# A change to a kernel

A Trainium2 kernel in raw Bass. Each change is traced through the code before it is run; then its result is given, and at the end why.

## The inputs

From the reference program:

~~~python
kernel_name = 'mk_lm_tower_d1_tok_ids256_r4_a9478b'
~~~

The reference program's inputs, by name, type and shape:

~~~text
x: int32 [128, 128]
L0_tok_emb_table: float32 [25001, 64]
L0_tok_geo_table: float32 [25001, 64]
L0_tok_visit_table: float32 [25001, 24]
L0_tok_w_item: float32 [64, 64]
L0_tok_b_item: float32 [64]
L0_tok_w_geo: float32 [64, 64]
L0_tok_b_geo: float32 [64]
L0_tok_w_visit: float32 [24, 64]
L0_tok_b_visit: float32 [64]
L0_tok_w_fuse: float32 [192, 64]
L0_tok_b_fuse: float32 [64]
L0_tok_ln_gamma: float32 [64]
L0_tok_ln_beta: float32 [64]
L0_attn_Wq: float32 [64, 64]
L0_attn_bq: float32 [64]
L0_attn_Wk: float32 [64, 64]
L0_attn_bk: float32 [64]
L0_attn_Wv: float32 [64, 64]
L0_attn_bv: float32 [64]
L0_attn_Wo: float32 [64, 64]
L0_attn_bo: float32 [64]
L0_ffn_attention_mask: float32 [8, 1, 1, 1024]
L0_ffn_wr: float32 [64, 1]
L0_ffn_br: float32 [1]
L0_ffn_w1: float32 [64, 256]
L0_ffn_b1: float32 [256]
L0_ffn_w2: float32 [256, 64]
L0_ffn_b2: float32 [64]
~~~

## The kernel

This version passes the check below. Parts that the changes do not touch are left out, as marked.

~~~python
from contextlib import ExitStack
import concourse.bass as bass
from concourse import mybir
F32 = mybir.dt.float32
F32R = mybir.dt.float32r
BF16 = mybir.dt.bfloat16
I32 = mybir.dt.int32
ALU = mybir.AluOpType
ACT = mybir.ActivationFunctionType
AX = mybir.AxisListType.X
P = 128
D = 64
VD = 24
FEAT = 2 * D + VD
HEADS = 4
HD = D // HEADS
HID = 4 * D
GB = 4
NG = P // GB
GT = GB * P
KEEP = P // 2 - 1
LN_EPS = 1e-5
SCALE = HD ** -0.5
LOWEST = -3.0e38
FIRST = 4
TAIL = P - GB * 4
PARTS = ((0, TAIL), (TAIL, P))
DVE_SUMS = ((0, 16), (16, 8), (24, 16), (40, 8), (48, 8), (56, 8), (TAIL, 8), (P - GB, GB))
POOL_SUMS = ((64, 8), (72, 8), (80, 8), (88, 8), (96, 8), (104, 8), (TAIL + 8, 4))
ACT_SCALES = (2, 5)
STORES = "DPDDPDDPPPDPDPD"
SPLIT_ROUNDS = 4
_COLS = [
    ("w_q", P), ("w_k", P), ("w_v", D), ("w_1", HID),
    ("w_ig", P), ("w_vi", 2 * P), ("w_fe", P), ("w_fo", P), ("w_fv", P), ("w_2", 2 * D),
    ("w_o", D), ("ident", P),
    ("gamma", D), ("beta", D), ("bv", D), ("b2", D), ("wr", D), ("br", 1),
    ("b_ig", 1), ("b_vi", 1), ("b_fu", 1), ("b_q", 1), ("b_k", 1), ("b_1", 2), ("lo_row", 1),
]
COL, _at = {}, 0
for _n, _c in _COLS:
    COL[_n] = (_at, _at + _c)
    _at += _c
PACKED = _at
SPLIT = COL["w_1"][1]
def build(nc, ids, table, packed, out):
    with ExitStack() as ctx:
        def sb(name, shape, dt=F32):
            return ctx.enter_context(nc.sbuf_tensor(name, shape, dt))
        def sem(name):
            return ctx.enter_context(nc.semaphore(name))
        wt = sb("wt", [P, PACKED])
        w = {n: wt[:, a:b] for n, (a, b) in COL.items()}
        w_hi = sb("w_hi", [P, SPLIT], F32R)
        w_lo = sb("w_lo", [P, SPLIT], F32R)
        hi = {n: w_hi[:, COL[n][0]:COL[n][1]] for n in ("w_q", "w_k", "w_v", "w_1")}
        lo = {n: w_lo[:, COL[n][0]:COL[n][1]] for n in ("w_q", "w_k", "w_v", "w_1")}
        wo_part = sb("wo_part", [P, 3, D], BF16)
        wo_rest = sb("wo_rest", [P, 2, D])
        ident = w["ident"]
        ident_bf = sb("ident_bf", [P, P], BF16)
        ones_r = sb("ones_r", [P, P], F32R)
        g_tenth = sb("g_tenth", [P, D])
        b_tenth = sb("b_tenth", [P, D])
        bq_lo = sb("bq_lo", [P, 1])
        ids_sb = sb("ids_sb", [P, P], I32)
        idx_all = sb("idx_all", [P, P], I32)
        valid = sb("valid", [P, P])
        R = sb("R", [P, P, D])
        Y = sb("Y", [P, P, D])
        W = sb("W", [P, P])
        idx = [sb(f"idx{p}", [P, GB], I32) for p in range(2)]
        G = [sb(f"G{p}", [P, GB, FEAT]) for p in range(2)]
        gv = sb("gv", [P, GB, VD])
        ig_in = sb("ig_in", [P, GT])
        vi_in = sb("vi_in", [P, P])
        cat = sb("cat", [P, GT])
        catv = sb("catv", [P, 2 * P])
        fused = sb("fused", [P, 2 * P])
# ... lines 80 to 87 left out
        x2s = sb("x2s", [P, GB, 2, D], F32R)
        x2t = sb("x2t", [P, GT], F32R)
        q_mask = sb("q_mask", [P, GT])
        q_s = sb("q_s", [P, GT], F32R)
        q_bd = [sb(f"q_bd{p}", [P, GB, 2, 2, P], F32R) for p in range(2)]
        k_pair = [sb(f"k_pair{p}", [P, 2, GT], F32R) for p in range(2)]
        k_bd = sb("k_bd", [P, GB, HEADS, P], F32R)
        k_hi = [sb(f"k_hi{p}", [P, GT], F32R) for p in range(2)]
        k_lo = [sb(f"k_lo{p}", [P, GT], F32R) for p in range(2)]
        V = [sb(f"V{p}", [P, GB, HEADS, HD + 1]) for p in range(2)]
        neg_max = sb("neg_max", [P, P])
        max_t = sb("max_t", [GB * HEADS, P], F32R)
        max_row = sb("max_row", [P, GB, HEADS * P], F32R)
        prob = sb("prob", [P, GB, HEADS, P])
        rsum = sb("rsum", [P, GB, HEADS])
        o = sb("o", [P, GB, P], BF16)
        o_t = sb("o_t", [P, GT], BF16)
# ... lines 105 to 113 left out
        equal = sb("equal", [P, P])
        order = sb("order", [P, P])
        room = sb("room", [P, 1])
        coef_t = sb("coef_t", [P, P])
        coef = sb("coef", [P, P])
        bank = [ctx.enter_context(nc.psum_tensor(f"bank{n}", [P, 512], F32)) for n in range(8)]
        ids_in = sem("ids_in")
        consts_in = sem("consts_in")
        consts_ready = sem("consts_ready")
        zeros_ready = sem("zeros_ready")
        bd_zeros_ready = sem("bd_zeros_ready")
        ids_ready = sem("ids_ready")
        gathered = [sem(f"gathered{p}") for p in range(2)]
        k_pair_in = [sem(f"k_pair_in{p}") for p in range(2)]
        q_bd_in = [sem(f"q_bd_in{p}") for p in range(2)]
        S = {n: sem(n) for n in (
            "idx_ready", "gv_ready", "gt_ready", "vt_ready", "gt_out", "vt_out", "ig_ready", "vi_ready",
            "cat_ready", "catv_ready", "fu_ready", "fused_ready", "ft_ready",
            "st1_ready", "mv1_ready", "rs1_ready", "rm1_ready", "t1_ready",
            "u0_ready", "u_ready", "h1_ready", "st2_ready", "mv2_ready", "rs2_ready", "x2_ready",
            "x2h_ready", "x2s_ready", "xt_ready", "x2t_ready", "q_ready", "k_ready", "v_ready",
            "qm_ready", "qs_ready", "kh_ready", "kl_ready", "v_out", "q_bd_in", "k_bd_in",
            "s_ready", "max_ready", "mt_ready", "max_t_ready", "max_row_in", "st_ready",
            "prob_ready", "pv_ready", "rsum_ready", "o_ready", "ot_ready", "o_t_ready", "wo_ready",
            "h2_ready", "st3_ready", "mv3_ready", "rs3_ready", "x3_ready", "x3h_ready",
            "x3s_ready", "xw_ready", "w_ready", "r_ready", "x3t_ready", "x3t_out", "f1_ready",
            "hid_ready", "f2_ready", "y_ready",
        )}
        wT_ready, topk_step, coefT_ready, cT_ready, coef_ready = (
            sem(n) for n in ("wT_ready", "topk_step", "coefT_ready", "cT_ready", "coef_ready"))
        scaled, summed, pool_scaled, pool_summed = (
            sem(n) for n in ("scaled", "summed", "pool_scaled", "pool_summed"))
        act_scaled = sem("act_scaled")
        stored = sem("stored")
        passed = sem("passed")
        def wait(eng, name, per, g, k=None, alone=False):
            k = per if k is None else k
            if type(g) is int:
                if g < 0:
                    return
                if g >= NG:
                    g, k = NG - 1, per
            eng.wait_ge(S[name], g * per + k)
            if alone and type(g) is not int:
                eng.sem_inc(passed, 1)
        def on(g):
            return type(g) is not int or 0 <= g < NG
        def of(tile, g):
            return tile[:, bass.ds(g * GB, GB)]
        def pipeline(eng, step, ahead=2):
            turns = (NG - ahead - FIRST) // 2
            for i in range(-2, FIRST):
                step(i, i % 2, i // 2)
            with eng.Fori(0, turns) as t:
                for odd in range(2):
                    step(t * 2 + (FIRST + odd), odd, t + FIRST // 2)
            for i in range(FIRST + 2 * turns, NG + 2):
                step(i, i % 2, i // 2)
        def late(i):
            return type(i) is int and i >= NG
        def ffn_bank(d, n):
            return bank[2 - n] if late(d + 1) else bank[7 - n]
        def wo_bank(e):
            return bank[3] if late(e + 1) else bank[6]
        block = ctx.enter_context(nc.Block())
        @block.sync
        def _(sp):
# ... lines 181 to 184 left out
            def step(i, odd, half):
                b, c = i + 1, i
                if on(c):
                    wait(sp, "max_t_ready", 1, c)
                    wait(sp, "st_ready", GB, c - 1)
                    sp.dma_start(max_row[0:1, :, :].rearrange("p b (h q) -> p (b h) q", h=HEADS
                                                              ).bitcast(F32),
                                 max_t[:, :].bitcast(F32)).then_inc(S["max_row_in"], 16)
                if on(b):
                    wait(sp, "kh_ready", 1, b)
                    wait(sp, "s_ready", GB, b - 1)
                    for h in range(HEADS):
                        rows = slice(32 * h, 32 * h + 32)
                        sp.dma_start(k_bd[rows, :, h, :].bitcast(F32),
                                     k_hi[1 - odd][rows, :].rearrange("p (b k) -> p b k", b=GB
                                                                      ).bitcast(F32)
                                     ).then_inc(S["k_bd_in"], 16)
                    wait(sp, "st_ready", GB, b - 2)
                    for pair in range(2):
                        rows = slice(64 * pair, 64 * pair + 64)
                        sp.dma_start(k_pair[1 - odd][0:64, pair, :].bitcast(F32),
                                     k_hi[1 - odd][rows, :].bitcast(F32)
                                     ).then_inc(k_pair_in[1 - odd], 16)
                    wait(sp, "qs_ready", 1, b)
                    for h in range(HEADS):
                        rows = slice(32 * h, 32 * h + 32)
                        for part in range(2):
                            at = 64 * part + 32 * (h % 2)
                            sp.dma_start(q_bd[1 - odd][at:at + 32, :, h // 2, h % 2, :].bitcast(F32),
                                         q_s[rows, :].rearrange("p (b q) -> p b q", b=GB
                                                                ).bitcast(F32)
                                         ).then_inc(q_bd_in[1 - odd], 16)
                    wait(sp, "kl_ready", 1, b)
                    for pair in range(2):
                        rows = slice(64 * pair, 64 * pair + 64)
# ... lines 220 to 223 left out
            def store(first, count):
                sp.dma_start(out[first:first + count, :, :].rearrange("b t d -> t b d"),
                             R[:, first:first + count, :]).then_inc(stored, 16)
# ... lines 227 to 238 left out
        def _(pool):
            def fetch(g, par):
                pool.tensor_copy(idx[par][:, :], of(idx_all, g)).then_inc(S["idx_ready"], 1)
                wait(pool, "idx_ready", 1, g, alone=True)
                wait(pool, "gt_ready", 1, g - 2, alone=True)
                wait(pool, "gv_ready", 1, g - 2, alone=True)
                wait(pool, "u_ready", 1, g - 2, alone=True)
                for b in range(GB):
                    pool.indirect_dma_start(
                        G[par][:, b, :], None, table,
                        bass.IndirectOffsetOnAxis(ap=idx[par][:, b:b + 1], axis=0),
                    ).then_inc(gathered[par], 16)
            def rstd(mv, rs, src, dst, g):
                wait(pool, src, 1, g, alone=True)
                pool.tensor_scalar(rs[:, :], mv[:, :, 1], LN_EPS, None, ALU.add
                                   ).then_inc(S[dst], 1)
                wait(pool, dst, 2, g, 1, alone=True)
                pool.tensor_tensor(rs[:, :], rs[:, :], minus_half[:, :], ALU.pow
                                   ).then_inc(S[dst], 1)
            def visit(g, par, g_half):
                pool.wait_ge(gathered[par], g_half * 64 + 64)
                wait(pool, "vt_ready", 1, g - 1, alone=True)
                pool.tensor_copy(gv[:, :, :], G[par][:, :, 2 * D:FEAT]).then_inc(S["gv_ready"], 1)
# ... lines 262 to 274 left out
            def add_routed(n):
                first, count = POOL_SUMS[n]
                part = slice(first, first + count)
                pool.tensor_tensor(Y[:, part, :], Y[:, part, :],
                                   coef[:, part].unsqueeze(2).to_broadcast([P, count, D]),
                                   ALU.mult).then_inc(pool_scaled, 1)
                pool.wait_ge(pool_scaled, n + 1)
                pool.tensor_tensor(R[:, part, :], R[:, part, :], Y[:, part, :], ALU.add
                                   ).then_inc(pool_summed, 1)
# ... lines 284 to 321 left out
            pool.wait_ge(coef_ready, 2)
            wait(pool, "y_ready", 1, NG - 2)
            add_routed(len(POOL_SUMS) - 1)
        @block.scalar
        def _(act):
            def scale_routed(n):
                act.wait_ge(coef_ready, 1)
                wait(act, "y_ready", 1, TAIL // GB - 1)
                first, count = DVE_SUMS[n]
                for q in range(first, first + count):
                    last = act.activation(Y[:, q, :], Y[:, q, :], ACT.Copy, scale=coef[:, q:q + 1])
                last.then_inc(act_scaled, 1)
            act.wait_ge(consts_ready, 1)
            act.wait_ge(zeros_ready, 3)
            def attention_out(e):
                wait(act, "ot_ready", 1, e)
                wait(act, "wo_ready", 1, e - 1)
                act.activation(o_t[:, :], bank[5][:, 0:GT // 2].bitcast(BF16), ACT.Copy
                               ).then_inc(S["o_t_ready"], 1)
            def step(i, odd, half):
# ... lines 342 to 359 left out
                if on(b):
                    wait(act, "xt_ready", 1, b)
                    wait(act, "v_ready", 1, b - 1)
                    act.activation(x2t[:, :], bank[4][:, :], ACT.Copy).then_inc(S["x2t_ready"], 1)
                if on(c):
                    wait(act, "mt_ready", 1, c)
                    wait(act, "max_row_in", 16, c - 1)
                    act.activation(max_t[:, :], bank[0][0:GB * HEADS, 0:P], ACT.Copy
                                   ).then_inc(S["max_t_ready"], 1)
                if on(b):
                    wait(act, "q_ready", 1, b)
                    wait(act, "qs_ready", 1, b - 1)
                    act.activation(q_mask[:, :].bitcast(F32R), bank[4][:, :], ACT.Identity,
                                   bias=bq_lo[:, :], scale=w["lo_row"]).then_inc(S["qm_ready"], 1)
                if late(i):
                    scale_routed(ACT_SCALES[i - NG])
                if on(d):
                    wait(act, "x3t_ready", 1, d)
# ... lines 378 to 381 left out
                if on(b):
                    wait(act, "k_ready", 1, b)
                    if on(b - 2):
                        act.wait_ge(k_pair_in[1 - odd], (half + odd) * 64)
                    wait(act, "k_bd_in", 64, b - 2)
                    act.activation(k_hi[1 - odd][:, :], bank[3][:, :], ACT.Identity,
                                   bias=w["b_k"]).then_inc(S["kh_ready"], 1)
                if on(d):
                    wait(act, "f2_ready", 1, d - 1)
# ... lines 391 to 393 left out
                                       bias=w["b_1"][:, m:m + 1]).then_inc(S["hid_ready"], 1)
                for s in range(GB):
                    if on(c):
                        wait(act, "pv_ready", 1, c - 1)
                        wait(act, "st_ready", GB, c, s + 1)
                        act.activation(prob[:, s, :, :].rearrange("p h q -> p (h q)"),
                                       bank[s][:, :], ACT.Exp, scale=SCALE
                                       ).then_inc(S["prob_ready"], 1)
                    if s == 0 and on(e) and not late(i):
                        attention_out(e)
            pipeline(act, step)
        @block.vector
        def _(dve):
            dve.wait_ge(ids_in, 16)
            dve.tensor_scalar(idx_all[:, :], ids_sb[:, :], 0, 25000, ALU.max, ALU.min
                              ).then_inc(ids_ready, 1)
            dve.tensor_scalar(valid[:, :], ids_sb[:, :], 0, None, ALU.not_equal
                              ).then_inc(ids_ready, 1)
            dve.memset(ones_r[:, :].bitcast(F32), 1.0)
            dve.wait_ge(consts_in, 16)
            dve.tensor_copy(w_hi[:, :], wt[:, 0:SPLIT])
            dve.tensor_copy(wo_part[:, 0, :], w["w_o"])
            dve.tensor_copy(ident_bf[:, :], ident)
            dve.tensor_scalar(g_tenth[:, :], w["gamma"], 0.1, None, ALU.mult)
            dve.tensor_scalar(b_tenth[:, :], w["beta"], 0.1, None, ALU.mult)
            dve.tensor_tensor(bq_lo[:, :], w["b_q"], w["lo_row"], ALU.mult).then_inc(topk_step, 1)
            dve.wait_ge(topk_step, 1)
            dve.tensor_tensor(w_lo[:, :], wt[:, 0:SPLIT], w_hi[:, :].bitcast(F32), ALU.subtract)
            dve.tensor_tensor(wo_rest[:, 0, :], w["w_o"], wo_part[:, 0, :], ALU.subtract
                              ).then_inc(topk_step, 1)
            dve.wait_ge(topk_step, 2)
            dve.tensor_copy(wo_part[:, 1, :], wo_rest[:, 0, :]).then_inc(topk_step, 1)
            dve.wait_ge(topk_step, 3)
            dve.tensor_tensor(wo_rest[:, 1, :], wo_rest[:, 0, :], wo_part[:, 1, :], ALU.subtract
                              ).then_inc(topk_step, 1)
            dve.wait_ge(topk_step, 4)
            dve.tensor_copy(wo_part[:, 2, :], wo_rest[:, 1, :]).then_inc(consts_ready, 1)
            for tile in q_bd:
                dve.memset(tile[:, :, :, :, :].bitcast(F32), 0.0)
            last = dve.memset(k_bd[:, :, :, :].bitcast(F32), 0.0)
            last.then_inc(bd_zeros_ready, 1)
            setup_steps = 4
            dve.wait_ge(consts_ready, 1)
            dve.wait_ge(zeros_ready, 3)
            def stats(src, st, done, g):
                for b in range(GB):
                    last = dve.bn_stats(st[:, b, :], src(b))
                last.then_inc(S[done], 1)
            def moments(st, mv, st_done, mv_done, g):
                wait(dve, st_done, 1, g, alone=True)
                for b in range(GB):
                    last = dve.bn_aggr(mv[:, b, :], st[:, b, :])
                last.then_inc(S[mv_done], 1)
            def normalize(dst, src, mv, rs, done, g):
                for b in range(GB):
                    last = dve.tensor_scalar(dst[:, b, :], src(b), mv[:, b, 0:1], rs[:, b:b + 1],
                                             ALU.subtract, ALU.mult)
                last.then_inc(S[done], 1)
            def split_hi(dst, src, done):
                dve.tensor_copy(dst[:, :, 0, :], src[:, :, :]).then_inc(S[done], 1)
            def split_lo(dst, src, hi_done, done, g):
                wait(dve, hi_done, 1, g)
                dve.tensor_tensor(dst[:, :, 1, :], src[:, :, :], dst[:, :, 0, :].bitcast(F32),
                                  ALU.subtract).then_inc(S[done], 1)
            def kept(g):
                return lambda s: R[:, bass.ds(g * GB + s, 1), :].rearrange("p b d -> p (b d)")
            ft = bank[5][:, 0:GB * D].rearrange("p (b d) -> p b d", b=GB)
            n = [setup_steps]
            def done(ins):
                n[0] += 1
                ins.then_inc(topk_step, 1)
                dve.wait_ge(topk_step, n[0])
            def take_weights(part):
                rows = slice(0, PARTS[part][1] - PARTS[part][0])
                dve.wait_ge(wT_ready, part + 1)
                done(dve.tensor_scalar(wt_rank[rows, :], bank[4 * (1 - part)][rows, 0:P],
                                       w["br"][rows, :], None, ALU.add))
            def rounds(part, r0, r1):
                rows = slice(0, PARTS[part][1] - PARTS[part][0])
                for r in range(r0, r1):
                    src = left if r else wt_rank
                    done(dve.max(top[rows, :], src[rows, :]))
                    done(dve.match_replace(left[rows, :], top[rows, :], src[rows, :], LOWEST))
            def select(part):
                rows = slice(0, PARTS[part][1] - PARTS[part][0])
                done(dve.max(top[rows, :], left[rows, :]))
                least = top[rows, KEEP % 8 - 1:KEEP % 8]
                dve.tensor_scalar(over[rows, :], wt_rank[rows, :], least, None, ALU.is_gt)
                done(dve.tensor_scalar(equal[rows, :], wt_rank[rows, :], least, None,
                                       ALU.is_equal))
                dve.tensor_reduce(room[rows, :], over[rows, :], AX, ALU.add, negate=True)
                done(dve.tensor_tensor_scan(order[rows, :], ones_r[rows, :].bitcast(F32),
                                            equal[rows, :], 0.0, ALU.mult, ALU.add))
                done(dve.tensor_scalar(room[rows, :], room[rows, :], float(KEEP), None, ALU.add))
                done(dve.scalar_tensor_tensor(order[rows, :], order[rows, :], room[rows, :],
                                              equal[rows, :], ALU.is_le, ALU.mult))
                done(dve.tensor_tensor(order[rows, :], order[rows, :], over[rows, :], ALU.add))
                dve.tensor_tensor(coef_t[rows, :], order[rows, :], wt_rank[rows, :], ALU.mult
                                  ).then_inc(coefT_ready, 1)
            def take_coef(part):
                dve.wait_ge(cT_ready, part + 1)
                first, end = PARTS[part]
                dve.tensor_copy(coef[:, first:end], bank[4][:, 0:end - first]
                                ).then_inc(coef_ready, 1)
                dve.wait_ge(coef_ready, part + 1)
            def add_routed(n):
                first, count = DVE_SUMS[n]
                part = slice(first, first + count)
                if n in ACT_SCALES:
                    dve.wait_ge(act_scaled, ACT_SCALES.index(n) + 1)
                else:
                    dve.tensor_tensor(Y[:, part, :], Y[:, part, :],
                                      coef[:, part].unsqueeze(2).to_broadcast([P, count, D]),
                                      ALU.mult).then_inc(scaled, 1)
                    dve.wait_ge(scaled, n + 1 - sum(m < n for m in ACT_SCALES))
                dve.tensor_tensor(R[:, part, :], R[:, part, :], Y[:, part, :], ALU.add
                                  ).then_inc(summed, 1)
            def ffn_out(d):
                wait(dve, "f2_ready", 1, d)
                dve.tensor_tensor(
                    of(Y, d), ffn_bank(d, 0)[:, 0:GB * D].rearrange("p (b d) -> p b d", b=GB),
                    w["b2"].unsqueeze(1).to_broadcast([P, GB, D]), ALU.add
                ).then_inc(S["y_ready"], 1)
            def maxima(c, seqs):
                for s in seqs:
                    wait(dve, "s_ready", GB, c, s + 1)
                    dve.tensor_reduce(neg_max[:, HEADS * s:HEADS * s + HEADS],
                                      bank[s][:, :].rearrange("p (h k) -> p h k", h=HEADS),
                                      AX, ALU.max, negate=True).then_inc(S["max_ready"], 1)
            def step(i, odd, half):
                a, b, c, e, d = i + 2, i + 1, i, i - 1, i - 2
                if on(d):
                    wait(dve, "wo_ready", 1, d)
                    dve.tensor_tensor(of(R, d), of(R, d),
                                      wo_bank(d)[:, 0:GB * D].rearrange("p (b d) -> p b d", b=GB),
                                      ALU.add).then_inc(S["h2_ready"], 1)
                if on(b):
                    moments(st2, mv2, "st2_ready", "mv2_ready", b)
# ... lines 532 to 538 left out
                if on(c):
                    maxima(c, (1,))
                if type(i) is int and i == NG - 2:
                    take_weights(0)
                if on(b):
# ... lines 544 to 551 left out
                if late(i):
                    add_routed(1 if i == NG else 4)
                if on(d):
                    wait(dve, "rs3_ready", 2, d)
# ... lines 556 to 561 left out
                if on(e):
                    pv = bank[5][:, 0:GB * HEADS * (HD + 1)].rearrange(
                        "p (b h d) -> p b h d", b=GB, h=HEADS)
                    wait(dve, "pv_ready", 1, e)
                    dve.reciprocal(rsum[:, :, :], pv[:, :, :, HD]).then_inc(S["rsum_ready"], 1)
                    wait(dve, "rsum_ready", 1, e)
                    wait(dve, "ot_ready", 1, e - 1)
                    dve.tensor_tensor(
                        o[:, :, 0:D].rearrange("p b (h d) -> p b h d", h=HEADS), pv[:, :, :, 0:HD],
                        rsum[:, :, :].unsqueeze(3).to_broadcast([P, GB, HEADS, HD]), ALU.mult
                    ).then_inc(S["o_ready"], 1)
                if on(b):
                    wait(dve, "qm_ready", 1, b)
                    if on(c):
                        dve.wait_ge(q_bd_in[odd], half * 128 + 128)
                    wait(dve, "s_ready", GB, b - 1)
                    dve.scalar_tensor_tensor(q_s[:, :], bank[4][:, :], w["b_q"], q_mask[:, :],
                                             ALU.add, ALU.subtract).then_inc(S["qs_ready"], 1)
                if on(a):
                    wait(dve, "ft_ready", 1, a, alone=True)
                    stats(lambda s: ft[:, s, :], st1, "st1_ready", a)
                if on(b):
                    wait(dve, "kh_ready", 1, b)
                    if on(b - 2):
                        dve.wait_ge(k_pair_in[1 - odd], (half + odd) * 64)
                    dve.scalar_tensor_tensor(k_lo[1 - odd][:, :], bank[3][:, :], w["b_k"],
                                             k_hi[1 - odd][:, :].bitcast(F32),
                                             ALU.add, ALU.subtract).then_inc(S["kl_ready"], 1)
                if on(a):
                    moments(st1, mv1, "st1_ready", "mv1_ready", a)
                    wait(dve, "mv1_ready", 1, a)
                    for s in range(GB):
                        last = dve.scalar_tensor_tensor(t1[:, s, :], ft[:, s, :], mv1[:, s, 0:1],
                                                        g_tenth[:, :], ALU.subtract, ALU.mult)
                    last.then_inc(S["t1_ready"], 1)
                if on(b):
                    wait(dve, "v_ready", 1, b)
                    wait(dve, "pv_ready", 1, b - 2)
                    dve.tensor_tensor(
                        V[1 - odd][:, :, :, 0:HD],
                        bank[4][:, 0:GB * D].rearrange("p (b h d) -> p b h d", b=GB, h=HEADS),
                        w["bv"].rearrange("p (h d) -> p h d", h=HEADS).unsqueeze(1).to_broadcast(
                            [P, GB, HEADS, HD]), ALU.add).then_inc(S["v_out"], 1)
                if on(d):
                    wait(dve, "xw_ready", 1, d)
                    dve.tensor_reduce(of(W, d), xw[:, :, :], AX, ALU.add
                                      ).then_inc(S["w_ready"], 1)
                if on(a):
                    wait(dve, "t1_ready", 1, a)
                    wait(dve, "u_ready", 1, a)
                    wait(dve, "rm1_ready", 1, a)
                    for s in range(GB):
                        last = dve.scalar_tensor_tensor(kept(a)(s), t1[:, s, :], rs1[:, s:s + 1],
                                                        u[:, s, :], ALU.mult, ALU.add)
                    last.then_inc(S["h1_ready"], 1)
                if on(a):
                    wait(dve, "h1_ready", 1, a, alone=True)
                    stats(kept(a), st2, "st2_ready", a)
                if type(i) is int and i == NG - 2:
                    rounds(0, 0, SPLIT_ROUNDS)
                if type(i) is int and i == NG - 1:
                    rounds(0, SPLIT_ROUNDS, KEEP // 8)
                    select(0)
                if type(i) is int and i == NG - 1:
                    take_coef(0)
                    wait(dve, "r_ready", 1, TAIL // GB - 1)
                    add_routed(0)
                if on(d) and not late(i):
                    ffn_out(d)
                if type(i) is int and i == NG:
                    add_routed(2)
                    add_routed(3)
# ... lines 634 to 636 left out
            select(1)
            ffn_out(NG - 2)
            add_routed(5)
            take_coef(1)
            wait(dve, "r_ready", 1, NG - 1)
            add_routed(6)
            ffn_out(NG - 1)
            wait(dve, "y_ready", 1, NG - 1)
            add_routed(7)
        @block.tensor
        def _(pe):
            pe.wait_ge(consts_ready, 1)
            pe.wait_ge(zeros_ready, 3)
            mm = nc.tensor.matmul
            def attention_t(e):
                wait(pe, "o_ready", 1, e)
                wait(pe, "t1_ready", 1, e + 3)
                for s in range(GB):
                    last = mm(bank[5][:, s * P // 2:(s + 1) * P // 2].bitcast(BF16),
                              o[:, s, :], ident_bf[:, :], start=True, stop=True,
                              is_transpose=True)
                last.then_inc(S["ot_ready"], 1)
            def project(e):
                wait(pe, "o_t_ready", 1, e)
                if late(e + 1):
                    wait(pe, "prob_ready", GB, e)
                else:
                    wait(pe, "hid_ready", 2, e - 1)
                for s in range(GB):
                    for n in range(3):
                        last = mm(wo_bank(e)[:, s * D:(s + 1) * D],
                                  o_t[0:D + 1, s * P:(s + 1) * P], wo_part[0:D + 1, n, :],
                                  start=(n == 0), stop=(n == 2))
                last.then_inc(S["wo_ready"], 1)
            def ffn_second(d):
                wait(pe, "hid_ready", 2, d)
                for s in range(GB):
                    for m in range(2):
                        last = mm(ffn_bank(d, 0)[:, s * D:(s + 1) * D],
                                  hid[:, m, s * P:(s + 1) * P], w["w_2"][:, m * D:(m + 1) * D], start=(m == 0), stop=(m == 1))
                last.then_inc(S["f2_ready"], 1)
            def weights_t(part):
                first, end = PARTS[part]
                wait(pe, "w_ready", 1, end // GB - 1)
                mm(bank[4 * (1 - part)][0:end - first, 0:P], W[:, first:end], ident,
                   start=True, stop=True, is_transpose=True).then_inc(wT_ready, 1)
            def coefficients(part):
                rows = slice(0, PARTS[part][1] - PARTS[part][0])
                pe.wait_ge(coefT_ready, part + 1)
                mm(bank[4][:, rows], coef_t[rows, :], ident[rows, rows],
                   start=True, stop=True, is_transpose=True).then_inc(cT_ready, 1)
            def values(e, odd, seqs):
                for s in seqs:
                    for h in range(HEADS):
                        at = (s * HEADS + h) * (HD + 1)
                        last = mm(bank[5][:, at:at + HD + 1], prob[:, s, h, :],
                                  V[1 - odd][:, s, h, :], start=True, stop=True)
                return last
            def scores_t(c, odd, seqs):
                for s in seqs:
                    tok = slice(s * P, (s + 1) * P)
                    mm(bank[s][:, :], ones_r[:, :], max_row[:, s, :], start=True, stop=False)
                    for pair in range(2):
                        last = mm(bank[s][:, pair * 2 * P:(pair + 1) * 2 * P],
                                  k_pair[odd][:, pair, tok],
                                  q_bd[odd][:, s, pair, :, :].rearrange("p h q -> p (h q)"),
                                  start=False, stop=(pair == 1))
                    last.then_inc(S["st_ready"], 1)
            def step(i, odd, half):
                a, b, c, e, d = i + 2, i + 1, i, i - 1, i - 2
                if type(i) is int and i == NG - 2:
                    weights_t(0)
                if type(i) is int and i == NG + 1:
                    weights_t(1)
                if on(a):
                    pe.wait_ge(gathered[odd], (half + 1) * 64 + 64)
                    wait(pe, "v_out", 1, a - 2)
                    for s in range(GB):
                        last = mm(bank[4][:, s * P:(s + 1) * P], G[odd][:, s, 0:2 * D], ident,
                                  start=True, stop=True, is_transpose=True)
                    last.then_inc(S["gt_ready"], 1)
                if on(a):
                    wait(pe, "gv_ready", 1, a)
                    wait(pe, "t1_ready", 1, a - 1)
                    wait(pe, "o_t_ready", 1, a - 4)
                    mm(bank[5][0:GB * VD, 0:P], gv[:, :, :].rearrange("p b d -> p (b d)"), ident,
                       start=True, stop=True, is_transpose=True).then_inc(S["vt_ready"], 1)
                if on(c):
                    wait(pe, "k_bd_in", 64, c)
                    wait(pe, "qs_ready", 1, c)
                    for s in range(GB):
                        wait(pe, "prob_ready", GB, c - 1, s + 1)
                        mm(bank[s][:, :], q_s[:, s * P:(s + 1) * P],
                           k_bd[:, s, :, :].rearrange("p h k -> p (h k)"), start=True, stop=True
                           ).then_inc(S["s_ready"], 1)
                if on(a):
                    wait(pe, "gt_out", 1, a)
                    wait(pe, "h2_ready", 1, a - 4)
                    mm(bank[6][:, :], w["w_ig"], ig_in[:, :], start=True, stop=True
                       ).then_inc(S["ig_ready"], 1)
                if on(e):
                    wait(pe, "prob_ready", GB, e)
                    wait(pe, "v_out", 1, e)
                    wait(pe, "vt_out", 1, e + 3)
                    values(e, odd, (0,))
                if on(a):
                    wait(pe, "vt_out", 1, a)
                    wait(pe, "y_ready", 1, a - 5)
                    for n in range(2):
                        last = mm(bank[7][:, n * P:(n + 1) * P],
                                  w["w_vi"][0:GB * VD, n * P:(n + 1) * P], vi_in[0:GB * VD, :],
                                  start=True, stop=True)
                    last.then_inc(S["vi_ready"], 1)
                if on(e):
                    values(e, odd, (1,))
                if on(a):
                    wait(pe, "catv_ready", 1, a)
                    mm(bank[6][:, 0:2 * P], w["w_fv"], catv[:, :], start=True, stop=False)
                    for n, wf in enumerate(("w_fe", "w_fo")):
                        last = mm(bank[6][:, 0:2 * P], w[wf],
                                  cat[:, :].rearrange("p (r s q) -> p s r q", r=2, s=2)[:, n],
                                  start=False, stop=(n == 1))
                    last.then_inc(S["fu_ready"], 1)
                if on(b):
                    wait(pe, "x2s_ready", 1, b)
                    wait(pe, "gt_out", 1, b + 1)
                    for s in range(GB):
                        last = mm(bank[4][:, s * P:(s + 1) * P],
                                  x2s[:, s, :, :].rearrange("p k d -> p (k d)").bitcast(F32),
                                  ident, start=True, stop=True, is_transpose=True)
                    last.then_inc(S["xt_ready"], 1)
                if on(e):
                    values(e, odd, (2,))
                if on(c):
                    wait(pe, "max_ready", GB, c)
                    mm(bank[0][:, 0:P], neg_max[:, :], ident, start=True, stop=True,
                       is_transpose=True).then_inc(S["mt_ready"], 1)
                if on(e):
                    values(e, odd, (3,)).then_inc(S["pv_ready"], 1)
                if on(b):
                    wait(pe, "x2t_ready", 1, b)
                    mm(bank[4][:, :], hi["w_q"], x2t[:, :], start=True, stop=False)
                    mm(bank[4][:, :], lo["w_q"], x2t[:, :], start=False, stop=True
                       ).then_inc(S["q_ready"], 1)
                if on(d):
                    wait(pe, "x3s_ready", 1, d)
                    wait(pe, "catv_ready", 1, d + 4)
                    for s in range(GB):
                        last = mm(ffn_bank(d, 0)[:, s * P:(s + 1) * P],
                                  x3s[:, s, :, :].rearrange("p k d -> p (k d)").bitcast(F32),
                                  ident, start=True, stop=True, is_transpose=True)
                    last.then_inc(S["x3t_ready"], 1)
                if on(b):
                    wait(pe, "max_ready", GB, b - 1)
                    mm(bank[3][:, :], hi["w_k"], x2t[:, :], start=True, stop=False)
                    mm(bank[3][:, :], lo["w_k"], x2t[:, :], start=False, stop=True
                       ).then_inc(S["k_ready"], 1)
                if on(e) and late(i):
                    attention_t(e)
                    project(e)
                if type(i) is int and i == NG + 1:
                    ffn_second(NG - 2)
                if on(a):
                    wait(pe, "fused_ready", 1, a)
                    wait(pe, "o_ready", 1, a - 3)
                    for n in range(2):
                        last = mm(bank[5][:, n * P:(n + 1) * P], fused[:, n * P:(n + 1) * P],
                                  ident, start=True, stop=True, is_transpose=True)
                    last.then_inc(S["ft_ready"], 1)
                if on(d):
                    wait(pe, "x3t_out", 1, d)
                    wait(pe, "fused_ready", 1, d + 4)
                    for m in range(2):
                        cols = slice(m * P, (m + 1) * P)
                        mm(ffn_bank(d, m)[:, :], hi["w_1"][:, cols], x3t[:, :],
                           start=True, stop=False)
                        mm(ffn_bank(d, m)[:, :], lo["w_1"][:, cols], x3t[:, :],
                           start=False, stop=True
                           ).then_inc(S["f1_ready"], 1)
                if on(c):
                    wait(pe, "max_row_in", 16, c)
                    pe.wait_ge(q_bd_in[odd], half * 128 + 128)
                    pe.wait_ge(k_pair_in[odd], half * 64 + 64)
                    scores_t(c, odd, (0,))
                if on(b):
                    wait(pe, "qs_ready", 1, b)
                    for s in range(GB):
                        xs = x2t[:, s * P:(s + 1) * P]
                        mm(bank[4][:, s * D:(s + 1) * D], xs, hi["w_v"], start=True, stop=False)
                        last = mm(bank[4][:, s * D:(s + 1) * D], xs, lo["w_v"],
                                  start=False, stop=True)
                    last.then_inc(S["v_ready"], 1)
                if on(c):
                    scores_t(c, odd, (1, 2))
                    if type(c) is int and c == NG - 1:
                        coefficients(0)
                    wait(pe, "kl_ready", 1, c + 1)
                    scores_t(c, odd, (3,))
                if on(e) and not late(i):
                    attention_t(e)
                if on(d) and not late(i):
                    ffn_second(d)
                if on(e) and not late(i):
                    project(e)
            pipeline(pe, step)
            coefficients(1)
            ffn_second(NG - 1)
def kernel(x, L0_tok_emb_table, L0_tok_geo_table, L0_tok_visit_table, L0_tok_w_item,
           L0_tok_b_item, L0_tok_w_geo, L0_tok_b_geo, L0_tok_w_visit, L0_tok_b_visit,
           L0_tok_w_fuse, L0_tok_b_fuse, L0_tok_ln_gamma, L0_tok_ln_beta, L0_attn_Wq, L0_attn_bq,
           L0_attn_Wk, L0_attn_bk, L0_attn_Wv, L0_attn_bv, L0_attn_Wo, L0_attn_bo,
           L0_ffn_attention_mask, L0_ffn_wr, L0_ffn_br, L0_ffn_w1, L0_ffn_b1, L0_ffn_w2,
# ... lines 849 to 851 left out
    from concourse.bass_utils import run_bass_kernel_spmd
    c = {n: np.zeros((P, b - a), np.float32) for n, (a, b) in COL.items()}
    def per_head(wt):
        wt = wt.reshape(wt.shape[0], HEADS, 1, HD)
        return np.broadcast_to(wt, (wt.shape[0], HEADS, 2, HD)).reshape(wt.shape[0], P)
    for n, src in (("w_q", L0_attn_Wq), ("w_k", L0_attn_Wk)):
        c[n][:D] = c[n][D:] = per_head(np.asarray(src).T)
    c["w_v"][:D] = c["w_v"][D:] = np.asarray(L0_attn_Wv).T
    c["w_1"][:D] = c["w_1"][D:] = np.asarray(L0_ffn_w1)
    c["w_ig"][:D, :D] = np.asarray(L0_tok_w_item)
    c["w_ig"][D:, D:] = np.asarray(L0_tok_w_geo)
# ... lines 863 to 879 left out
    c["b_1"][:, 0], c["b_1"][:, 1] = np.asarray(L0_ffn_b1)[:P], np.asarray(L0_ffn_b1)[P:]
    c["lo_row"][:, 0] = np.arange(P) // HD % 2
    arrays = {
        "ids": np.ascontiguousarray(np.asarray(x).T),
# ... lines 884 to 886 left out
    }
    nc = bacc.Bacc("TRN2", target_bir_lowering=False, num_devices=1)
    args = [nc.dram_tensor(n, a.shape, mybir.dt.from_np(a.dtype), kind="ExternalInput").ap()
            for n, a in arrays.items()]
    out = nc.dram_tensor("out", (P, P, D), F32, kind="ExternalOutput").ap()
# ... lines 892 to 895 left out
~~~

## The check

Each version is built for the chip and then run in the instruction-level simulator with its race detector on. The run must end, and the outputs must be finite and agree with the reference within bounds. A version can fail by a data race, a semaphore race, a deadlock, NaN or inf, wrong values, a read of memory that it has not written, or a refusal by the build. The simulator fills memory that was never written with NaN and refuses most reads of bytes that still belong to an earlier tile.

## Change 1, to the kernel above

~~~diff
--- before.py
+++ after.py
@@ -55,6 +55,7 @@
         w_lo = sb("w_lo", [P, SPLIT], F32R)
         hi = {n: w_hi[:, COL[n][0]:COL[n][1]] for n in ("w_q", "w_k", "w_v", "w_1")}
         lo = {n: w_lo[:, COL[n][0]:COL[n][1]] for n in ("w_q", "w_k", "w_v", "w_1")}
+        v_parts = sb("v_parts", [P, 2, D], F32R)
         wo_part = sb("wo_part", [P, 3, D], BF16)
         wo_rest = sb("wo_rest", [P, 2, D])
         ident = w["ident"]
@@ -132,7 +133,7 @@
             "st1_ready", "mv1_ready", "rs1_ready", "rm1_ready", "t1_ready",
             "u0_ready", "u_ready", "h1_ready", "st2_ready", "mv2_ready", "rs2_ready", "x2_ready",
             "x2h_ready", "x2s_ready", "xt_ready", "x2t_ready", "q_ready", "k_ready", "v_ready",
-            "qm_ready", "qs_ready", "kh_ready", "kl_ready", "v_out", "q_bd_in", "k_bd_in",
+            "qm_ready", "qs_ready", "kh_ready", "kl_ready", "v_lo_ready", "v_out", "k_bd_in",
             "s_ready", "max_ready", "mt_ready", "max_t_ready", "max_row_in", "st_ready",
             "prob_ready", "pv_ready", "rsum_ready", "o_ready", "ot_ready", "o_t_ready", "wo_ready",
             "h2_ready", "st3_ready", "mv3_ready", "rs3_ready", "x3_ready", "x3h_ready",
@@ -412,6 +413,7 @@
             dve.memset(ones_r[:, :].bitcast(F32), 1.0)
             dve.wait_ge(consts_in, 16)
             dve.tensor_copy(w_hi[:, :], wt[:, 0:SPLIT])
+            dve.tensor_copy(v_parts[:, 0, :], w["w_v"])
             dve.tensor_copy(wo_part[:, 0, :], w["w_o"])
             dve.tensor_copy(ident_bf[:, :], ident)
             dve.tensor_scalar(g_tenth[:, :], w["gamma"], 0.1, None, ALU.mult)
@@ -419,6 +421,8 @@
             dve.tensor_tensor(bq_lo[:, :], w["b_q"], w["lo_row"], ALU.mult).then_inc(topk_step, 1)
             dve.wait_ge(topk_step, 1)
             dve.tensor_tensor(w_lo[:, :], wt[:, 0:SPLIT], w_hi[:, :].bitcast(F32), ALU.subtract)
+            dve.tensor_tensor(v_parts[:, 1, :], w["w_v"], v_parts[:, 0, :].bitcast(F32),
+                              ALU.subtract)
             dve.tensor_tensor(wo_rest[:, 0, :], w["w_o"], wo_part[:, 0, :], ALU.subtract
                               ).then_inc(topk_step, 1)
             dve.wait_ge(topk_step, 2)
@@ -597,15 +601,20 @@
                 if on(b):
                     wait(dve, "v_ready", 1, b)
                     wait(dve, "pv_ready", 1, b - 2)
+                    v_new = V[1 - odd][:, :, :, 0:HD]
+                    v_ps = bank[4][:, :].rearrange("p (b k h d) -> p b k h d", b=GB, k=2, h=HEADS)
                     dve.tensor_tensor(
-                        V[1 - odd][:, :, :, 0:HD],
-                        bank[4][:, 0:GB * D].rearrange("p (b h d) -> p b h d", b=GB, h=HEADS),
+                        v_new, v_ps[:, :, 1],
                         w["bv"].rearrange("p (h d) -> p h d", h=HEADS).unsqueeze(1).to_broadcast(
-                            [P, GB, HEADS, HD]), ALU.add).then_inc(S["v_out"], 1)
+                            [P, GB, HEADS, HD]), ALU.add).then_inc(S["v_lo_ready"], 1)
                 if on(d):
                     wait(dve, "xw_ready", 1, d)
                     dve.tensor_reduce(of(W, d), xw[:, :, :], AX, ALU.add
                                       ).then_inc(S["w_ready"], 1)
+                if on(b):
+                    wait(dve, "v_lo_ready", 1, b)
+                    dve.tensor_tensor(v_new, v_new, v_ps[:, :, 0], ALU.add
+                                      ).then_inc(S["v_out"], 1)
                 if on(a):
                     wait(dve, "t1_ready", 1, a)
                     wait(dve, "u_ready", 1, a)
@@ -771,13 +780,13 @@
                     wait(pe, "max_ready", GB, c)
                     mm(bank[0][:, 0:P], neg_max[:, :], ident, start=True, stop=True,
                        is_transpose=True).then_inc(S["mt_ready"], 1)
-                if on(e):
-                    values(e, odd, (3,)).then_inc(S["pv_ready"], 1)
                 if on(b):
                     wait(pe, "x2t_ready", 1, b)
                     mm(bank[4][:, :], hi["w_q"], x2t[:, :], start=True, stop=False)
                     mm(bank[4][:, :], lo["w_q"], x2t[:, :], start=False, stop=True
                        ).then_inc(S["q_ready"], 1)
+                if on(e):
+                    values(e, odd, (3,)).then_inc(S["pv_ready"], 1)
                 if on(d):
                     wait(pe, "x3s_ready", 1, d)
                     wait(pe, "catv_ready", 1, d + 4)
@@ -821,10 +830,9 @@
                 if on(b):
                     wait(pe, "qs_ready", 1, b)
                     for s in range(GB):
-                        xs = x2t[:, s * P:(s + 1) * P]
-                        mm(bank[4][:, s * D:(s + 1) * D], xs, hi["w_v"], start=True, stop=False)
-                        last = mm(bank[4][:, s * D:(s + 1) * D], xs, lo["w_v"],
-                                  start=False, stop=True)
+                        last = mm(bank[4][:, s * P:(s + 1) * P], x2t[:, s * P:(s + 1) * P],
+                                  v_parts[:, :, :].rearrange("p k d -> p (k d)"),
+                                  start=True, stop=True)
                     last.then_inc(S["v_ready"], 1)
                 if on(c):
                     scores_t(c, odd, (1, 2))
~~~

### Trace

Step 1. The hunks, in diff order.
- `v_parts` is added: SBUF, [128, 2, 64] F32R, 512 bytes per partition.
- In `S`, the name `q_bd_in` goes and `v_lo_ready` comes, so the semaphore count is unchanged.
- Setup on the vector engine gains a copy of `w_v` into `v_parts[:, 0, :]`.
- Setup gains a subtract into `v_parts[:, 1, :]`.
- The V evacuation of bank 4 becomes two adds. The low half plus `bv` increments `v_lo_ready`. After the `W` reduce, the high half is added in place and increments `v_out`.
- On the tensor engine, `values(e, odd, (3,))` with its `pv_ready` increment moves behind the q matmuls.
- The V matmul becomes one [128 x 128] product per sequence, so all 512 columns of bank 4 are written instead of 256.

Step 2. Is the removed `S["q_bd_in"]` still used? The printed uses are `q_bd_in[1 - odd]` and `q_bd_in[odd]`, which name the separate list `q_bd_in = [sem(...)]`. No printed line indexes `S` with that name. Lines 220 to 223 are left out; the visible waits on this transfer all use the list.

Step 3. Who writes `v_parts` before its first read? The copy into half 0 stands before the `bq_lo` instruction that increments `topk_step`. The subtract stands after `dve.wait_ge(topk_step, 1)`. The vector queue is strict FIFO, so the copy is complete by then. Half 1 precedes the last setup copy, which increments `consts_ready`, and the tensor engine opens with `pe.wait_ge(consts_ready, 1)`. Both halves are written in time.

Step 4. Shapes and values. The moving operand is [128, 128], with high weights in columns 0..63 and low ones in 64..127. Sequence s fills columns 128s..128s+127 of bank 4, 512 fp32 in all, which is exactly 2 KiB. The view `p (b k h d)` with b=4, k=2, h=4, d=16 covers 512 columns, and `k=1` picks the low half. The sum is low + `bv` + high, the same terms as before. Each product has `start=True, stop=True` and nothing accumulates, so clearing the written bits for the bank does no harm; the Trainium skill's PSUM page says only bits are cleared, not data. Each add has one PSUM input and one SBUF input, which is legal.

Step 5. Does the moved `values` call make a cycle? It now stands behind `wait(pe, "x2t_ready", 1, b)`. That needs the scalar copy, which waits on `xt_ready` of b and `v_ready` of b-1. `xt_ready` needs `x2s_ready` of b, whose producer lies in left-out vector lines 544 to 551, printed as preceding the `pv_ready` wait of e. For i=5, b=6 and e=4: the visible chain to `x2t_ready` 7 contains no wait on `pv_ready` 5. The vector `q_s` step does follow the `pv_ready` wait, but `values(4, ..., (3,))` comes before any tensor wait on `qs_ready` of b=6. The printed lines show no cycle.

Step 6. Is V complete before use? At step i, `values(e, odd, (0,))` follows `wait(pe, "v_out", 1, e)`, and `v_out` is now on the second add. The first add waits for `pv_ready` of b-2, so the buffer of the same parity is free. Between the adds stands `wait(dve, "v_lo_ready", 1, b)`, which covers the in-place read of `v_new`. At i=-1, b=0, so that wait is for 1 and the increment precedes it. The last is i=30, b=31, waiting for 32.

Step 7. Who overwrites bank 4 after the V product, now that its read ends later? The ordinary next writer is the `gt` transpose at the next step. At i=6, a=8 and `wait(pe, "v_out", 1, a - 2)` asks for `v_out` >= 7, which is group 6, the b of step 5. That closes for every step with a <= 31, so up to i=29.

Step 8. At i=30, a=32 is off, so that wait is absent. The first tensor instruction of the step is `weights_t(0)`. With PARTS[0] = (0, 112), its wait is `w_ready` for group 112//4-1 = 27, a value of 28. It then transposes `W[:, 0:112]` into `bank[4 * (1 - 0)][0:112, 0:128]`, which is bank 4, columns 0..127. Which instruction releases it?

Step 9. `w_ready` reaches 28 at d=27, so in vector step i=29. In the same step b=30. The new vector order is: low add of group 30, then `dve.tensor_reduce(of(W, d), ...)` with its `w_ready` increment to 28, then the high add of group 30, which reads `v_ps[:, :, 0]` in bank 4. Its columns for sequence 0 are 0..63 across all partitions. Formerly the only V read stood in front of the reduce, so `w_ready` 28 implied it was finished. Now the releasing semaphore fires before the last read is issued.

Step 10. Could another wait on the tensor engine order the two? After the group-30 V product in step 29 come `scores_t` (1, 2), `kl_ready` of 30, `scores_t` (3), `attention_t(28)`, waiting `o_ready` of 28 and `t1_ready` of 31, `ffn_second(27)`, waiting `hid_ready`, and `project(28)`, waiting `o_t_ready` and `hid_ready`. On the vector queue `kl_ready` of 30, `o_ready` of 28 and `t1_ready` of 31 all stand before the low add. `hid_ready` of 27 comes from the scalar engine's f1 evacuation, fed by `x3t_out` of 27, whose printed consumers carry no `v_out`. The `v_out` waits passed so far are for e=28 and a-2=29, at most 30; group 30 needs 31. Nothing orders the high add before the transpose. The overlap is partitions 0..111, columns 0..63, a write by the tensor engine against a read by the vector engine, in one bank and quadrants. The PSUM page calls such simultaneous access a collision and demands a semaphore guard.

Step 11. Other bank 4 writers at the end. The `xt` transpose at i=30 waits for `x2s_ready` of 31, produced in vector step 30, behind the high add of group 30. `coefficients(0)` at i=31 waits for `coefT_ready`, incremented in `select(0)` at vector step 31, behind the high add of group 31. `weights_t(1)` uses bank 0. These are all ordered.

Step 12. Weighing. Setup, shapes, the moved `values` and the steady loop hold. The one fault is the order lost between the high add of group 30 and `weights_t(0)`: the transpose is released by a `w_ready` increment that now precedes the read. The forecast is that the race detector reports a conflict on bank 4 near the end of the pipeline; wrong values from the overwritten V sums would be only a schedule-dependent consequence.

Verdict before the run: it fails with a data race (chance of passing: 7 in 100).

### Result

The version failed with a data race.

~~~text
PsumBankConflict: PSUM bank conflict (core 0): PE WRITE(bank4) and the earlier DVE READ(bank4) both use PSUM bank 4, partitions 0-31, and nothing orders them: the earlier instruction is DVE instruction #1738 and engine PE is only synchronized with DVE instructions through #1737.
Prior Instruction I-2146 : DVE TensorTensor wait:S[v_lo_ready]>=R[DVE_tmp_1926] out=[dt.float32@V0_set:[[272, 128], [17, 16], [1, 16]]] in=[dt.float32@V0_set:[[272, 128], [17, 16], [1, 16]], dt.float32@bank4_set:[[512, 128], [128, 4], [1, 64]]] op=AluOpType.add  update:S[v_out]++1
Current Instruction I-3320 :  PE Matmult wait:S[w_ready]>=28 out=[dt.float32@bank4_set:[[512, 112], [1, 128]]] in=[dt.float32@wt_set+1536:[[1993, 128], [1, 128]], dt.float32@W_set:[[128, 128], [1, 112]]] start_tensor_calc=True stop_tensor_calc=True is_transpose=True tile_size=(128, 128) tile_position=(0, 0)  update:S[wT_ready]++1
~~~

## Trying a fix

Steps 8 to 10 found this fault. I-3320 is `weights_t(0)`, whose wait is `w_ready` >= 28; I-2146 (#1738) is group 30's high add. The tensor engine knows the vector engine only through #1737, the `W` reduce. The transpose must also wait for `v_out` 31.

~~~diff
--- before.py
+++ after.py
@@ -715,4 +715,5 @@
                 a, b, c, e, d = i + 2, i + 1, i, i - 1, i - 2
                 if type(i) is int and i == NG - 2:
+                    wait(pe, "v_out", 1, NG - 2)
                     weights_t(0)
                 if type(i) is int and i == NG + 1:
~~~

`wait(pe, "v_out", 1, NG - 2)` asks for 31, the increment of group 30's high add, so the bank 4 read ends before the transpose writes. That add waits only for `v_lo_ready` 31 and directly follows the reduce already waited for, so no cycle appears. No semaphore or space is added. Later bank 4 writers remain ordered as step 11 counts. What remains is a second fault hidden by the first, perhaps in left-out lines. Chance of passing: 91 in 100.

The patched version passed the check.

The pass confirms that a wait for `v_out` 31 orders the high add of group 30 before the transpose, and that no deadlock or further fault shows in the check; the patched version was not run on a chip. The patch cures the fault. The count is exactly that add's increment, so all it gives up is letting the transpose run beside this read.

## Why change 1 failed

The deciding rule is on the Trainium skill's PSUM page: accesses by two engines to one bank and quadrant need a semaphore guard.

In the passing kernel the sole V read stood before the reduce on the FIFO vector queue, so the reduce's increment of `w_ready` also implied that the read had finished. `weights_t(0)` had no guard of its own for bank 4 and lived on that order.

A run on a chip could go wrong too: by the PSUM page an actual overlap raises `PSUM_COLLISION` and colliding reads mostly return wrong data. Not run.

The trace in hindsight. Steps 8 to 10 decided the case, and they hold.

Step 5 (no cycle) and step 11 (order of `xt`) rested on the unprinted producer of `x2s_ready`, and step 10 on the left-out evacuation behind `hid_ready`. The message settles step 10. The patched version keeps the moved `values` call and the removed name; its pass settles for the checker that step 5's order does not deadlock and that the name of step 2 is not needed, and it reports no conflict for the writers of step 11. No second fault showed.

To carry over. When a read of a buffer, or a part of it, is moved behind another instruction on the same engine, check every later writer of that buffer that relied on that instruction's semaphore, and in PSUM every other engine's access to the same bank and quadrant that relied on it, including the last steps, where the usual wait falls away because its group is out of range.
